# A change to a kernel

A Trainium2 kernel in raw Bass. Each change is traced through the code before it is run; then its result is given, and at the end why.

## The inputs

From the reference program:

~~~python
kernel_name = 'mk_adaln_d1_jaxref_r8_b3495e'
_drawn_inputs = setup_inputs
def setup_inputs(seed: int=0):
    np.random.seed(seed)
    _w = jnp.asarray
    def _L0_attn_setup():
        import jax, jax.numpy as jnp
        import numpy as np
        NUM_GROUPS = 8
        key = jax.random.key(seed)
        k1, k2, k3, k4 = jax.random.split(key, 4)
        B, S, D = (1, 512, 128)
        hidden_states = jax.random.normal(k1, (B, S, D), dtype=jnp.float32)
        Wq = jax.random.normal(k2, (D, D), dtype=jnp.float32) * D ** (-0.5)
        Wk = jax.random.normal(k3, (D, D), dtype=jnp.float32) * D ** (-0.5)
        Wv = jax.random.normal(k4, (D, D), dtype=jnp.float32) * D ** (-0.5)
        return {'hidden_states': hidden_states, 'Wq': Wq, 'Wk': Wk, 'Wv': Wv}
    _L0_attn_in = _L0_attn_setup()
    def _L0_ffn_setup():
        import jax, jax.numpy as jnp
        import numpy as np
        TOP_P = 0.3
        key = jax.random.key(seed)
        k1, k2, k3, k4 = jax.random.split(key, 4)
        B, S, D, H, E = (4, 512, 128, 128, 8)
        x = jax.random.normal(k1, (B, S, D), dtype=jnp.float32)
        gate_W = jax.random.normal(k2, (E, D), dtype=jnp.float32) / np.float32(np.sqrt(D))
        expert_W = jax.random.normal(k3, (E, H, D), dtype=jnp.float32) / np.float32(np.sqrt(D))
        out_W = jax.random.normal(k4, (D, H), dtype=jnp.float32) / np.float32(np.sqrt(H))
        return {'x': x, 'gate_W': gate_W, 'expert_W': expert_W, 'out_W': out_W}
    _L0_ffn_in = _L0_ffn_setup()
    _L0_c = _w((lambda *s: np.random.randn(*s).astype(np.float32) * 0.05)(1, 128))
    _L0_wmod = _w((lambda *s: np.random.randn(*s).astype(np.float32) * 0.05)(128, 6 * 128) * 128 ** (-0.5))
    _d = {'L0_attn_hidden_states': _L0_attn_in['hidden_states'], 'L0_attn_Wq': _L0_attn_in['Wq'], 'L0_attn_Wk': _L0_attn_in['Wk'], 'L0_attn_Wv': _L0_attn_in['Wv'], 'L0_ffn_gate_W': _L0_ffn_in['gate_W'], 'L0_ffn_expert_W': _L0_ffn_in['expert_W'], 'L0_ffn_out_W': _L0_ffn_in['out_W'], 'L0_c': _L0_c, 'L0_wmod': _L0_wmod}
    _x0 = _d['L0_attn_hidden_states']
    _d['L0_attn_hidden_states'] = jax.random.normal(jax.random.fold_in(jax.random.key(seed), 1), (1, 2048, 128), dtype=_x0.dtype)
    del _x0
    return _d
def setup_inputs(seed=0):
    import zlib
    import numpy as np
    out = dict(_drawn_inputs(seed))
    spreads = {}
    factors = {}
    for name, (base, spread) in spreads.items():
        noise = np.random.default_rng([zlib.crc32(name.encode()), seed]).standard_normal(out[name].shape)
        drawn = base * np.exp(spread * noise) if base else spread * noise
        out[name] = jnp.asarray(drawn.astype(out[name].dtype))
    for name, factor in factors.items():
        out[name] = (out[name] * factor).astype(out[name].dtype)
    return out
~~~

## The kernel

This version passes the check below. Parts that the changes do not touch are left out, as marked.

~~~python
from contextlib import ExitStack
import concourse.bass as bass
from concourse import mybir
F32 = mybir.dt.float32
BF16 = mybir.dt.bfloat16
ALU = mybir.AluOpType
ACT = mybir.ActivationFunctionType
AX = mybir.AxisListType
P = 128
S, D = 2048, 128
NH = 8
HD = D // NH
NE = 8
TOP_P = 0.3
EPS = 1e-5
GATE_FLOOR = 0.25
NT = S // P
TG = 4
GROUP = TG * P
NG = S // GROUP
# ... lines 21 to 101 stand in the diff
    last_batch = {n: b for b, (n, _) in enumerate(batches)}
    act_slot = {s: k for k, s in enumerate([s for s in steps if s[0] in IN_ACT_RING])}
    vec_slot = {s: k for k, s in enumerate([s for s in steps if s[0] in IN_VEC_RING])}
    diagonal = [b for b, (n, j) in enumerate(batches) if j >= TG * (n // 2)]
    def first_query(b):
        n, j = batches[b]
        return max(0, j - TG * (n // 2)) * P
    def masks_until(b):
        return sum(1 for d in diagonal if d <= b)
    with ExitStack() as ctx:
        def sb(name, shape, dt):
            return ctx.enter_context(nc.sbuf_tensor(name, shape, dt))
        def sem(name):
            return ctx.enter_context(nc.semaphore(name))
        act_ps = ctx.enter_context(nc.psum_tensor("act_ps", [P, ACT_RING, BANK], F32))
        vec_ps = ctx.enter_context(nc.psum_tensor("vec_ps", [P, VEC_RING, 2, BANK], F32))
        ctx_ps = ctx.enter_context(nc.psum_tensor("ctx_ps", [P, BANK], F32))
        x_sb = sb("x_sb", [P, NT, D], F32)
        w_sb = sb("w_sb", [P, 4, D], F32)
# ... lines 121 to 123 left out
        gate_w = sb("gate_w", [NE, D], F32)
        gate_w_t = sb("gate_w_t", [P, NE], F32)
        expert_w = sb("expert_w", [P, 2, D], F32)
        ffn_w = sb("ffn_w", [P, 2, D], F32)
        c_col = sb("c_col", [P, 1], F32)
        silu = sb("silu", [P, 4], F32)
        silu_wide = sb("silu_wide", [P, P], F32)
        wmod = sb("wmod", [P, 6, D], F32)
# ... lines 132 to 136 left out
        ident = sb("ident", [P, P], F32)
        ident_bf = sb("ident_bf", [P, P], BF16)
        mask = sb("mask", [P, P], BF16)
        ones = sb("ones", [P, P], F32)
        ones_row = sb("ones_row", [2, S], BF16)
        half_neg = sb("half_neg", [P, TG], F32)
        bn = sb("bn", [P, TG, 6], F32)
        mean_var = sb("mean_var", [P, 2, TG, 2], F32)
        var_eps = sb("var_eps", [P, 2, TG], F32)
        rstd = sb("rstd", [P, 2, TG], F32)
# ... lines 147 to 160 stand in the diff
        sum_inv = sb("sum_inv", [P, TG, HALF], F32)
        h2_t = sb("h2_t", [P, GROUP], F32)
        logits = sb("logits", [P, TG, NE], F32)
        top = sb("top", [P, TG], F32)
        shifted = sb("shifted", [P, TG, NE], F32)
# ... lines 166 to 169 left out
        flags = sb("flags", [P, TG, NE], F32)
        count = sb("count", [P, TG, 2], F32)
        expert_scale = sb("expert_scale", [P, TG, 2], F32)
        ffn_part = sb("ffn_part", [P, TG, D], F32)
        result = sb("result", [P, 2, TG, D], F32)
# ... lines 175 to 180 stand in the diff
        ones_in = sem("ones_in")
        act_filled = sem("act_filled")
        act_drained = sem("act_drained")
        vec_filled = sem("vec_filled")
        vec_drained = sem("vec_drained")
        vec_order = sem("vec_order")
        exp_c = sem("exp_c")
        silu_ready = sem("silu_ready")
        gates_ready = sem("gates_ready")
        wv_ready = sem("wv_ready")
        var_ready = sem("var_ready")
        rstd_ready = sem("rstd_ready")
        pool_order = sem("pool_order")
        norm_ready = sem("norm_ready")
# ... lines 195 to 202 stand in the diff
        pv_done = sem("pv_done")
        ctx_copied = sem("ctx_copied")
# ... lines 205 to 273 stand in the diff
                    sp.dma_start(out_tiles[:, TG * g:TG * g + TG, :], result[:, g % 2]).then_inc(out_stored[g], 16)
            for g in range(NG):
                sp.wait_ge(out_stored[g], 16)
        @block.gpsimd
        def _(pool):
            pool.memset(ident[:, :], 0.0).then_inc(const_ready, 1)
# ... lines 280 to 310 stand in the diff
                    q0 = first_query(b)
                    part = probs[:, b % PROB_BUFS, :, q0:q0 + P]
                    pool.wait_ge(act_drained, act_slot[step] + 1)
                    pool.affine_select(out=part, in_=part, compare_op=ALU.is_ge, fill=0.0, base=0,
                                       pattern=[[0, HALF], [1, P]], channel_multiplier=-1).then_inc(masked, 1)
        @block.scalar
# ... lines 317 to 323 stand in the diff
                    k = act_slot[step]
                    bank = act_ps[:, k % ACT_RING, :]
                    act.wait_ge(act_filled, k + 1)
                if step[0] == "scores":
                    _, b, e = step
                    q0 = first_query(b)
# ... lines 330 to 335 stand in the diff
                    act.copy(out_w_t[:, :], bank[:, 0:D])
                    drained(act.copy(gate_w_t[:, :], bank[:, D:D + NE]))
                elif step[0] == "norm_t":
                    g = step[1]
                    act.wait_ge(gates_ready, 1)
                    drained(act.activation(h_t[:, g * GROUP:(g + 1) * GROUP], bank, ACT.Identity,
                                           scale=mod_col[:, 2:3], bias=mod_col[:, 0:1]))
                elif step[0] == "project":
                    g = step[1]
                    act.wait_ge(vec_filled, vec_slot[step] + 1)
                    act.copy(piece[0][:, :, g * GROUP:(g + 1) * GROUP],
                             vec_ps[:, vec_slot[step] % VEC_RING]).then_inc(piece_ready[0], 1)
                elif step[0] == "values":
                    g = step[1]
                    act.wait_ge(const_ready, CONSTS["v_one"])
                    drained(act.copy(v_aug[:, TG * g:TG * g + TG, :, 0:HD],
                                     bank.rearrange("p (t h d) -> p t h d", t=TG, h=NH)))
# ... lines 353 to 360 stand in the diff
                    act.wait_ge(pv_done, last_batch[n] + 1)
                    if n >= 2:
                        act.wait_ge(vec_filled, vec_slot[("context_t", n - 2)] + 1)
                    act.copy(ctx_t[:, n % 2, :], ctx_ps[:, :]).then_inc(ctx_copied, 1)
                elif step[0] == "norm2_t":
                    g = step[1]
                    if g:
                        act.wait_ge(vec_filled, vec_slot[("ffn", g - 1)] + 1)
                    drained(act.activation(h2_t[:, :], bank, ACT.Identity,
                                           scale=mod_col[:, 3:4], bias=mod_col[:, 1:2]))
                elif step[0] == "logits":
# ... lines 372 to 374 left out
                    drained(act.copy(logits[:, :, :], bank[:, 0:TG * NE].rearrange("p (t e) -> p t e", t=TG)))
                elif step[0] == "gate":
# ... lines 377 to 380 left out
        def _(dve):
            chain = [0]
            def link(instruction):
                chain[0] += 1
                instruction.then_inc(vec_order, 1)
                dve.wait_ge(vec_order, chain[0])
            dve.wait_ge(exp_c, 1)
            link(dve.tensor_scalar(silu[:, 1:2], silu[:, 0:1], 1.0, None, ALU.add))
            link(dve.reciprocal(silu[:, 2:3], silu[:, 1:2]))
            link(dve.tensor_tensor(silu[:, 3:4], c_col[:, :], silu[:, 2:3], ALU.mult))
            dve.wait_ge(const_ready, CONSTS["ones"])
            dve.tensor_scalar(silu_wide[:, :], ones[:, :], silu[:, 3:4], None, ALU.mult).then_inc(silu_ready, 1)
            for step in steps:
                if step in vec_slot:
                    k = vec_slot[step]
                    banks = vec_ps[:, k % VEC_RING]
                    dve.wait_ge(vec_filled, k + 1)
# ... lines 398 to 405 stand in the diff
                        dve.wait_ge(x_in_sem[g], 16)
                    for t in range(TG):
                        instruction = dve.bn_stats(bn[:, t, :], x_sb[:, TG * g + t, :])
                    link(instruction)
                    for t in range(TG):
                        instruction = dve.bn_aggr(mean_var[:, k % 2, t, :], bn[:, t, :])
                    link(instruction)
# ... lines 413 to 416 left out
                elif step[0] in ("normalize", "normalize2"):
                    g = step[1]
                    k = norm_no[("stats" + step[0][9:], g)]
                    if k >= 2:
                        name, h = norms[k - 2]
                        dve.wait_ge(act_filled, act_slot[("norm" + name[5:] + "_t", h)] + 1)
# ... lines 423 to 426 left out
                elif step[0] == "modulation":
                    dve.tensor_copy(mod_col[:, 0:2], banks[:, 0, 0:2])
                    dve.tensor_scalar(mod_col[:, 2:4], banks[:, 0, 2:4], 1.0, None, ALU.add)
                    raw = banks[:, 1, 0:2 * D].rearrange("p (g d) -> p g d", g=2)
                    dve.tensor_copy(gate_raw[:, :, :], raw).then_inc(vec_drained, 1)
                    dve.wait_ge(vec_drained, k + 1)
                    link(dve.tensor_scalar(gate_sign[:, :, :], gate_raw[:, :, :], 0.0, 2.0, ALU.is_ge, ALU.mult))
                    link(dve.tensor_scalar(gate_sign[:, :, :], gate_sign[:, :, :], -1.0, None, ALU.add))
                    link(dve.scalar_tensor_tensor(gate_size[:, :, :], gate_raw[:, :, :], -1.0, gate_raw[:, :, :],
                                                  ALU.mult, ALU.max))
                    link(dve.scalar_tensor_tensor(gates[:, :, :], gate_size[:, :, :], GATE_FLOOR, gate_sign[:, :, :],
                                                  ALU.max, ALU.mult))
                    dve.wait_ge(act_drained, act_slot[("weights",)] + 1)
                    dve.tensor_tensor(wv_gated[:, :], w_t[:, 2, :], gates[:, 0, :],
                                      ALU.mult).then_inc(gates_ready, 1)
                elif step[0] == "expert_out":
                    dve.tensor_tensor(ffn_w[:, :, :], banks[:, 0, 0:2 * D].rearrange("p (e d) -> p e d", e=2),
                                      gates[:, 1:2, :].broadcast_to([P, 2, D]), ALU.mult).then_inc(vec_drained, 1)
                elif step[0] == "project":
# ... lines 446 to 465 stand in the diff
                    dve.tensor_tensor(pieces[:, :, 1, :], whole, pieces[:, :, 0, :],
                                      ALU.subtract).then_inc(max_ready, 1)
                    dve.wait_ge(max_ready, n + 1)
                elif step[0] == "context_t":
                    n = step[1]
                    g, first = n // 2, (n % 2) * HALF * HD
                    heads = banks[:, 0, :].rearrange("p (t h v) -> p t h v", t=TG, h=HALF)
                    link(dve.reciprocal(sum_inv[:, :, :], heads[:, :, :, HD]))
                    dve.tensor_tensor(ctx_norm[:, :, :].rearrange("p t (h d) -> p t h d", h=HALF),
                                      heads[:, :, :, 0:HD],
                                      sum_inv[:, :, :].unsqueeze(3).broadcast_to([P, TG, HALF, HD]),
                                      ALU.mult).then_inc(vec_drained, 1)
                    dve.wait_ge(vec_drained, k + 1)
                    part = x_sb[:, TG * g:TG * g + TG, first:first + HALF * HD]
                    link(dve.tensor_tensor(part, part, ctx_norm[:, :, :], ALU.add))
                elif step[0] == "gate":
                    g = step[1]
                    dve.wait_ge(act_drained, act_slot[("logits", g)] + 1)
# ... lines 484 to 496 left out
                elif step[0] == "ffn":
# ... lines 498 to 500 left out
                    flat = banks.rearrange("p b (t e d) -> p (b t) e d", t=TG // 2, e=2)
                    for t in range(TG):
                        instruction = dve.scalar_tensor_tensor(
                            ffn_part[:, t, :], flat[:, t, 0, :], expert_scale[:, t, 0:1], x_sb[:, TG * g + t, :],
                            ALU.mult, ALU.add)
                    link(instruction)
                    for t in range(TG):
                        instruction = dve.scalar_tensor_tensor(
                            result[:, g % 2, t, :], flat[:, t, 1, :], expert_scale[:, t, 1:2], ffn_part[:, t, :],
                            ALU.mult, ALU.add)
                        if t == TG - 2:
                            instruction.then_inc(vec_order, 1)
                            chain[0] += 1
                            dve.wait_ge(vec_order, chain[0])
# ... lines 515 to 520 stand in the diff
                    bank = act_ps[:, k % ACT_RING, :]
                    filled = act_filled
                    if k >= ACT_RING:
                        pe.wait_ge(act_drained, k - ACT_RING + 1)
                if step in vec_slot:
                    k = vec_slot[step]
                    banks = vec_ps[:, k % VEC_RING]
                    filled = vec_filled
                    if k >= VEC_RING:
                        pe.wait_ge(vec_drained, k - VEC_RING + 1)
                last = None
                if step[0] == "scores":
                    _, b, e = step
# ... lines 534 to 562 stand in the diff
                    n, j = batches[b]
                    g, q0 = n // 2, first_query(b)
                    pe.wait_ge(act_drained, act_slot[("scores", b, HALF - 1)] + 1)
                    if b in diagonal:
                        pe.wait_ge(masked, masks_until(b))
                    if j % TG == 0 and n % 2 == 0 and j // TG == g:
                        pe.wait_ge(act_drained, act_slot[("values", g)] + 1)
                    if j == 0 and n:
                        pe.wait_ge(ctx_copied, n)
                    for e in range(HALF):
                        last = pe.matmul(ctx_ps[VW * e:VW * e + VW, q0:], v_aug[:, j, HALF * (n % 2) + e, :],
# ... lines 574 to 579 stand in the diff
                    for w in range(3):
                        last = pe.transpose(bank[:, w * D:(w + 1) * D], w_sb[:, w, :], ident[:, :])
                elif step[0] == "ffn_weights":
                    pe.transpose(bank[:, 0:D], w_sb[:, 3, :], ident[:, :])
# ... lines 584 to 589 stand in the diff
                        last = pe.matmul(banks[:, 1, m * D:(m + 1) * D], silu_wide[:, :], wmod[:, s, :],
                                         start=True, stop=True)
                elif step[0] == "expert_out":
                    pe.wait_ge(expert_in, 16)
                    pe.wait_ge(act_drained, act_slot[("ffn_weights",)] + 1)
                    for m in range(2):
                        last = pe.matmul(banks[:, 0, m * D:(m + 1) * D], expert_w[:, m, :], out_w_t[:, :],
                                         start=True, stop=True)
                elif step[0] in ("norm_t", "norm2_t"):
                    m = norm_no[("stats" + step[0][4:-2], step[1])]
                    for t in range(TG):
                        pe.wait_ge(norm_ready, TG * m + t + 1)
                        last = pe.transpose(bank[:, t * P:(t + 1) * P], normed[:, m % 2, t, :], ident[:, :])
                elif step[0] == "project":
                    g = step[1]
                    pe.wait_ge(act_drained, act_slot[("norm_t", g)] + 1)
                    for qk in range(2):
                        last = pe.matmul(banks[:, qk, :], w_t[:, qk, :], h_t[:, g * GROUP:(g + 1) * GROUP],
                                         start=True, stop=True)
                elif step[0] == "values":
                    g = step[1]
                    pe.wait_ge(gates_ready, 1)
                    for t in range(TG):
                        last = pe.matmul(bank[:, t * D:(t + 1) * D], h_t[:, (TG * g + t) * P:(TG * g + t + 1) * P],
                                         wv_gated[:, :], start=True, stop=True)
                elif step[0] == "max_t":
                    n = step[1]
# ... lines 617 to 624 stand in the diff
                    for t in range(TG):
                        last = pe.transpose(banks[:, 0, t * P:(t + 1) * P], ctx_t[:, n % 2, t * P:(t + 1) * P],
                                            ident[:, :])
                elif step[0] == "logits":
                    g = step[1]
                    pe.wait_ge(act_drained, act_slot[("norm2_t", g)] + 1)
                    for t in range(TG):
                        last = pe.matmul(bank[:, t * NE:(t + 1) * NE], h2_t[:, t * P:(t + 1) * P], gate_w_t[:, :],
                                         start=True, stop=True)
                elif step[0] == "ffn":
                    g = step[1]
                    for t in range(TG):
                        last = pe.matmul(banks[:, t // 2, (t % 2) * 2 * D:(t % 2 + 1) * 2 * D],
                                         h2_t[:, t * P:(t + 1) * P], ffn_w[:, :, :].rearrange("p e d -> p (e d)"),
                                         start=True, stop=True)
                if last is not None:
                    last.then_inc(filled, 1)
_INS = ["L0_attn_hidden_states", "L0_attn_Wq", "L0_attn_Wk", "L0_attn_Wv", "L0_ffn_gate_W", "L0_ffn_expert_W",
        "L0_ffn_out_W", "L0_c", "L0_wmod"]
def kernel(**inputs):
# ... lines 645 to 649 left out
    for name in _INS:
        a = np.ascontiguousarray(inputs[name])
        arrays[f"in_{name}"] = a
        args.append(nc.dram_tensor(f"in_{name}", a.shape, mybir.dt.from_np(a.dtype), kind="ExternalInput").ap())
# ... lines 654 to 657 left out
~~~

## The check

Each version is built for the chip and then run in the instruction-level simulator with its race detector on. The run must end, and the outputs must be finite and agree with the reference within bounds. A version can fail by a data race, a semaphore race, a deadlock, NaN or inf, wrong values, a read of memory that it has not written, or a refusal by the build. The simulator fills memory that was never written with NaN and refuses most reads of bytes that still belong to an earlier tile.

## Change 1, to the kernel above

~~~diff
--- before.py
+++ after.py
@@ -21,81 +21,121 @@
 HALF = 4
 NI = 2 * NG
 VW = 32
-MAIN = 3 * HD
+PRODUCTS = [(0, 0), (0, 1), (0, 2), (1, 0), (1, 1), (1, 2), (2, 0)]
+NPR = len(PRODUCTS)
+ROWS = NPR * HD
+SHIFT_ROWS = 2
 SCORE_SCALE = HD ** -0.5
 MASKED = -(2.0 ** 100)
 ACT_RING, VEC_RING = 3, 2
 PROB_BUFS = 4
-PV_LAG = 2
 BANK = 512
-IN_ACT_RING = {"weights", "ffn_weights", "norm_t", "values", "max_t", "scores", "norm2_t", "logits"}
-IN_VEC_RING = {"modulation", "expert_out", "project", "maxima", "context_t", "ffn"}
+IN_ACT_RING = {"spread_q", "weights", "ffn_weights", "norm_t", "values", "max_t", "scores", "norm2_t", "logits"}
+IN_VEC_RING = {"spread_k", "modulation", "expert_out", "project", "maxima", "context_t", "ffn"}
 def item_batches():
     return [(n, j) for n in range(NI) for j in range(TG * (n // 2) + TG)]
+def score_width(n, j):
+    return GROUP - max(0, j - TG * (n // 2)) * P
+def maxima_width(n, i, c):
+    return min(BANK, (TG * (n // 2) + i + 1) * P - c * BANK)
+def prepare(g):
+    return [("stats", g), ("normalize", g), ("norm_t", g), ("project", g), ("values", g)]
 def plan():
-    steps = [("stats", 0), ("weights",), ("modulation",), ("normalize", 0), ("norm_t", 0), ("project", 0),
-             ("ffn_weights",), ("expert_out",), ("values", 0)]
     batches = item_batches()
-    first = {}
-    for b, (n, j) in enumerate(batches):
-        first.setdefault(n, b)
-    units = []
+    maxima = [[("maxima", n, i, e, c) for i in range(TG) for e in range(HALF // 2) for c in range(n // 2 + 1)]
+              for n in range(NI)]
+    order = [("stats", 0), ("constants",), ("weights",), ("modulation",), ("normalize", 0), ("norm_t", 0),
+             ("project", 0), ("stats", 1)]
+    for h in range(HALF):
+        order += [("spread_k", h), ("spread_q", h)]
+        if h % 2:
+            order += [m for m in maxima[0] if m[3] == h // 2]
+    order += [("max_sum", 0), ("normalize", 1), ("norm_t", 1), ("max_t", 0), ("project", 1)]
+    for h in range(HALF, NH):
+        order += [("spread_k", h), ("spread_q", h)]
+    order += [("values", 0), ("values", 1), ("ffn_weights",), ("expert_out",)]
+    def cost(s):
+        if s[0] == "scores":
+            w = score_width(*batches[s[1]])
+            return w / 2.4 + 3, w / 1.2 + 51, 200
+        if s[0] == "maxima":
+            w = maxima_width(s[1], s[2], s[4])
+            return w / 1.2 + 6 + (110 if s[4] == s[1] // 2 else 0), 2 * w * 1.042 + 65, 200
+        if s[0] == "probs_v":
+            return score_width(*batches[s[1]]) * 4 / 2.4 + 80, 0, 200
+        return {"context": (0, 480, 200), "context_t": (430, 850, 200), "stats2": (0, 1250, 1200),
+                "normalize2": (0, 1250, 200), "norm2_t": (430, 620, 200), "logits": (430, 230, 200),
+                "gate": (0, 1700, 200), "ffn": (1720, 1700, 200), "max_sum": (0, 350, 200),
+                "max_t": (220, 480, 2600), "stats": (0, 1250, 1200), "normalize": (0, 1250, 200),
+                "norm_t": (430, 620, 200), "project": (1710, 3300, 22000), "values": (860, 480, 200)}[s[0]]
+    on_act = {"scores", "context", "norm2_t", "logits", "max_t", "norm_t", "values", "normalize", "normalize2"}
+    maxima_stream = []
+    for n in range(1, NI):
+        maxima_stream += maxima[n] + [("max_sum", n), ("max_t", n)]
+        if n in (1, 3):
+            maxima_stream += prepare(n // 2 + 2)
+    streams = [[], maxima_stream, [("probs_v", b) for b in range(len(batches))],
+               [("scores", b, e) for b in range(len(batches)) for e in range(HALF)]]
+    done = {s: 0.0 for s in order}
+    done[("max_t", 0)] = 3000.0
+    last_batch = {n: b for b, (n, _) in enumerate(batches)}
+    now = {"pe": 0.0, "act": 0.0, "vec": 0.0}
+    drained = {"act": [0.0] * ACT_RING, "vec": [0.0] * VEC_RING}
+    def ready(s):
+        if s[0] == "scores":
+            needs = [("max_t", batches[s[1]][0])] + ([("probs_v", s[1] - PROB_BUFS)] if s[1] >= PROB_BUFS else [])
+        elif s[0] == "probs_v":
+            n, j = batches[s[1]]
+            needs = [("scores", s[1], HALF - 1)] + ([("context", n - 1)] if n and j == 0 else [])
+        elif s[0] == "maxima":
+            needs = [("project", s[1] // 2)]
+        else:
+            needs = [before[s]] if s in before else []
+        if any(m not in done for m in needs):
+            return None
+        late = 700 if s[0] == "probs_v" and j >= TG * (n // 2) else 0
+        return max([done[m] for m in needs] + [0.0]) + late
+    before = {}
     for n in range(NI):
-        g = n // 2
-        units.append([("maxima", n, i, e, c) for i in range(TG) for e in range(HALF // 2) for c in range(g + 1)])
-    def prepare(g):
-        return [[("stats", g)], [("normalize", g), ("norm_t", g)], [("project", g), ("values", g)]]
-    lead = 3
-    due = {n: max(0, first[n] - lead) for n in range(NI)}
-    queue = []
-    extra = {b: [] for b in range(len(batches) + 16)}
-    steps += sum(prepare(1), []) + units[0] + [("max_sum", 0), ("max_t", 0)]
-    at = {2: 0, 3: first[2]}
-    for g in range(2, NG):
-        for k, s in enumerate(prepare(g)):
-            extra[at[g] + k] += s
-    todo = [(n, u) for n in range(1, NI) for u in units[n]]
-    done = 0
-    needed = {n: sum(len(units[m]) for m in range(1, n + 1)) for n in range(1, NI)}
-    owed = 0.0
-    pending = []
-    for b, (n, j) in enumerate(batches):
-        for s in extra[b]:
-            steps.append(s)
-        rate = max([(needed[m] - done) / max(1, due[m] - b) for m in range(1, NI) if needed[m] > done] or [0])
-        owed += rate
-        take = []
-        while owed >= 1 - 1e-9 and done < len(todo):
-            m, u = todo[done]
-            if ("project", m // 2) not in steps:
-                break
-            take.append(u)
-            done += 1
-            owed -= 1
-            if done == needed[m]:
-                take += [("max_sum", m), ("max_t", m)]
-        k = (len(take) + 1) // 2
-        steps += [("scores", b, 0), ("scores", b, 1)] + take[:k] + [("scores", b, 2), ("scores", b, 3)] + take[k:]
-        steps += [s for s in pending if s[0] <= b and steps.extend(s[1])] and []
-        pending = [s for s in pending if s[0] > b]
-        if b >= PV_LAG:
-            steps.append(("probs_v", b - PV_LAG))
-            m, jj = batches[b - PV_LAG]
-            if jj == TG * (m // 2) + TG - 1:
-                pending += finish(m, b)
-    for b in range(len(batches) - PV_LAG, len(batches)):
-        steps.append(("probs_v", b))
-    pending += finish(NI - 1, len(batches))
-    for s in sorted(pending, key=lambda s: s[0]):
-        steps += s[1]
-    return steps
-def finish(n, b):
-    out = [(b, [("context", n)]), (b + 1, [("context_t", n)])]
-    if n % 2:
-        g = n // 2
-        out += [(b + 1, [("stats2", g)]), (b + 2, [("normalize2", g), ("norm2_t", g)]), (b + 3, [("logits", g)]),
-                (b + 4, [("gate", g)]), (b + 5, [("ffn", g)])]
-    return out
+        before[("max_sum", n)] = maxima[n][-1]
+        before[("max_t", n)] = ("max_sum", n)
+        before[("context", n)] = ("probs_v", last_batch[n])
+        before[("context_t", n)] = ("context", n)
+    for g in range(NG):
+        for chain in ([("context_t", 2 * g + 1), ("stats2", g), ("normalize2", g), ("norm2_t", g), ("logits", g),
+                       ("gate", g), ("ffn", g)], prepare(g)):
+            before |= dict(zip(chain[1:], chain[:-1]))
+    while any(streams):
+        options = []
+        for rank, stream in enumerate(streams):
+            if stream and (at := ready(stream[0])) is not None:
+                s = stream[0]
+                ring = "act" if s[0] in IN_ACT_RING else "vec" if s[0] in IN_VEC_RING else None
+                if ring:
+                    at = max(at, drained[ring][0])
+                options.append((max(at, now["pe"]), rank))
+        start, rank = min(options)
+        s = streams[rank].pop(0)
+        on_pe, taken, passes = cost(s)
+        if on_pe:
+            now["pe"] = start + on_pe
+        end = start + on_pe
+        if taken:
+            engine = "act" if s[0] in on_act else "vec"
+            now[engine] = end = max(now[engine], end + 100) + taken
+        if s[0] in IN_ACT_RING:
+            drained["act"] = drained["act"][1:] + [end + 60]
+        if s[0] in IN_VEC_RING:
+            drained["vec"] = drained["vec"][1:] + [end + 60]
+        done[s] = end + passes
+        order.append(s)
+        if s[0] == "probs_v" and last_batch[batches[s[1]][0]] == s[1]:
+            n = batches[s[1]][0]
+            streams[0] += [("context", n), ("context_t", n)]
+            if n % 2:
+                streams[0] += [("stats2", n // 2), ("normalize2", n // 2), ("norm2_t", n // 2), ("logits", n // 2),
+                               ("gate", n // 2), ("ffn", n // 2)]
+    return order
 def block_kernel(nc, x_in, wq_in, wk_in, wv_in, gate_w_in, expert_w_in, out_w_in, c_in, wmod_in, out):
     steps = plan()
     batches = item_batches()
@@ -147,14 +187,15 @@
         normed = sb("normed", [P, 2, TG, D], F32)
         h_t = sb("h_t", [P, S], F32)
         piece = [sb(f"piece{k}", [P, 2, S], BF16) for k in range(3)]
-        left = sb("left", [P, 2, 2, GROUP], F32)
+        left = sb("left", [P, 2, GROUP], F32)
         q_stack = sb("q_stack", [P, NH, S], BF16)
         k_stack = sb("k_stack", [P, NH, S], BF16)
         v_aug = sb("v_aug", [P, NT, NH, VW], F32)
-        part_max = sb("part_max", [P, 2, TG, 2, 2, NG], F32)
+        part_max = sb("part_max", [P, 2, TG, HALF, NG], F32)
         neg_max = sb("neg_max", [P, TG * HALF], F32)
-        max_piece = sb("max_piece", [P, 2, TG, 2, 2, 2], BF16)
-        max_row = sb("max_row", [8, 2, GROUP], BF16)
+        max_piece = sb("max_piece", [P, 2, TG, SHIFT_ROWS, HALF], BF16)
+        max_row = sb("max_row", [SHIFT_ROWS * HALF, 2, GROUP], BF16)
+        spread = sb("spread", [P, 2, 3, NH, NPR, HD], BF16)
         probs = sb("probs", [P, PROB_BUFS, HALF, GROUP], F32)
         ctx_t = sb("ctx_t", [P, 2, GROUP], F32)
         ctx_norm = sb("ctx_norm", [P, TG, HALF * HD], F32)
@@ -175,6 +216,7 @@
         scratch = nc.dram_tensor("piece_scratch", (3, 2, D, S), BF16, kind="Internal").ap()
         x_in_sem = [sem(f"x_in{g}") for g in range(NG)]
         w_in = sem("w_in")
+        c_loaded = sem("c_loaded")
         mod_in = sem("mod_in")
         expert_in = sem("expert_in")
         const_ready = sem("const_ready")
@@ -195,8 +237,7 @@
         piece_ready = [sem(f"piece_ready{k}") for k in range(3)]
         stored = [sem(f"stored{g}") for g in range(NG)]
         stored_lo = [sem(f"stored_lo{g}") for g in range(NG)]
-        main_in = [sem(f"main_in{g}") for g in range(NG)]
-        rest_in = [sem(f"rest_in{g}") for g in range(NG)]
+        stack_in = [sem(f"stack_in{g}") for g in range(NG)]
         max_ready = sem("max_ready")
         max_in = [sem(f"max_in{n}") for n in range(NI)]
         masked = sem("masked")
@@ -205,69 +246,44 @@
         shift_ready = sem("shift_ready")
         gate_exp = sem("gate_exp")
         out_stored = [sem(f"out_stored{g}") for g in range(NG)]
-        CONSTS = dict(ident=2, ident_bf=4, mask=6, ones=7, half_neg=8, ones_row=9, v_zero=10, v_one=11)
-        N_MAIN = 2 * 3 * 2
-        N_REST = 2 * (3 + 4)
+        CONSTS = dict(ident=2, ones=3, half_neg=4, ident_bf=6, mask=8, spread=9 + 2 * NPR, ones_row=10 + 2 * NPR, v_one=12 + 2 * NPR)
         norms = [s for s in steps if s[0] in ("stats", "stats2")]
         norm_no = {s: k for k, s in enumerate(norms)}
-        main_rows = [(0, 0), (0, 1), (1, 0)]
-        rest_rows = {0: [(1, 1), (0, 2), (2, 0)], 1: [(1, 1), (0, 2), (2, 0), (1, 2)]}
-        main_at = {0: 0, 1: 64}
-        rest_at = {0: MAIN + 2, 1: 0}
-        stack_rows = {0: 2 * MAIN + 2, 1: 64 + MAIN + 2}
         x_tiles = x_in.rearrange("b (t p) d -> p (b t) d", p=P)
         out_tiles = out.rearrange("b (t p) d -> p (b t) d", p=P)
         block = ctx.enter_context(nc.Block())
         @block.sync
         def _(sp):
-            sp.dma_start(x_sb[:, 0:TG, :], x_tiles[:, 0:TG, :]).then_inc(x_in_sem[0], 16)
-            sp.dma_start(c_col[:, :], c_in.rearrange("a d -> d a")).then_inc(mod_in, 16)
-            sp.dma_start(wmod[:, :, :], wmod_in.rearrange("d (s n) -> d s n", s=6)).then_inc(mod_in, 16)
-            for k, w in enumerate((wq_in, wk_in, wv_in, out_w_in)):
-                sp.dma_start(w_sb[:, k, :], w).then_inc(w_in, 16)
-            sp.dma_start(gate_w[:, :], gate_w_in).then_inc(w_in, 16)
-            sp.dma_start(expert_w[:, :, :], expert_w_in[0:2].rearrange("e h d -> h e d")).then_inc(expert_in, 16)
-            for g in range(1, NG):
+            for g in range(NG):
                 sp.dma_start(x_sb[:, TG * g:TG * g + TG, :],
                              x_tiles[:, TG * g:TG * g + TG, :]).then_inc(x_in_sem[g], 16)
             sp.wait_ge(const_ready, CONSTS["ones_row"])
-            for h in range(NH):
-                r = main_at[h % 2] + MAIN
-                sp.dma_start(k_stack[r:r + 2, h, :], ones_row[:, :]).then_inc(ones_in, 16)
-            def stack(qk, piece_no, row, odd, cols, done):
-                dst = (q_stack, k_stack)[qk][row:row + HD, odd::2, cols]
-                src = scratch[piece_no, qk, :, cols].rearrange("(e t p) c -> t p e c", t=2, p=HD)[odd]
-                sp.dma_start(dst, src).then_inc(done, 16)
+            sp.dma_start(k_stack[ROWS:ROWS + SHIFT_ROWS, :, :],
+                         ones_row[:, :].unsqueeze(1).broadcast_to([SHIFT_ROWS, NH, S])).then_inc(ones_in, 16)
             for step in steps:
-                if step[0] == "project":
+                if step[0] == "project" and step[1]:
                     g = step[1]
                     cols = slice(g * GROUP, (g + 1) * GROUP)
-                    for k in range(2):
+                    for k in range(3):
                         sp.wait_ge(piece_ready[k], g + 1)
                         sp.dma_start(scratch[k, :, :, cols].rearrange("a p c -> p a c"),
-                                     piece[k][:, :, cols]).then_inc(stored[g], 16)
+                                     piece[k][:, :, cols]).then_inc(stored[g] if k < 2 else stored_lo[g], 16)
                     sp.wait_ge(stored[g], 32)
-                    for odd in range(2):
-                        for r, pieces in enumerate(main_rows):
-                            for qk in range(2):
-                                stack(qk, pieces[qk], main_at[odd] + r * HD, odd, cols, main_in[g])
-                    sp.wait_ge(piece_ready[2], g + 1)
-                    sp.dma_start(scratch[2, :, :, cols].rearrange("a p c -> p a c"),
-                                 piece[2][:, :, cols]).then_inc(stored_lo[g], 16)
-                    sp.wait_ge(stored_lo[g], 16)
-                    for odd in range(2):
-                        for r, pieces in enumerate(rest_rows[odd]):
-                            for qk in range(2):
-                                stack(qk, pieces[qk], rest_at[odd] + r * HD, odd, cols, rest_in[g])
+                    lowest = [(r, qk) for r, pair in enumerate(PRODUCTS) for qk in range(2) if pair[qk] == 2]
+                    higher = [(r, qk) for r, pair in enumerate(PRODUCTS) for qk in range(2) if pair[qk] != 2]
+                    for r, qk in higher + lowest:
+                        if (r, qk) == lowest[0]:
+                            sp.wait_ge(stored_lo[g], 16)
+                        src = scratch[PRODUCTS[r][qk], qk, :, cols].rearrange("(h p) c -> p h c", p=HD)
+                        sp.dma_start((q_stack, k_stack)[qk][r * HD:(r + 1) * HD, :, cols],
+                                     src).then_inc(stack_in[g], 16)
                 elif step[0] == "max_t":
                     n = step[1]
                     g, first = n // 2, HALF * (n % 2)
                     sp.wait_ge(act_drained, act_slot[step] + 1)
-                    for odd in range(2):
-                        for a in range(2):
-                            r = main_at[odd] + MAIN + a
-                            sp.dma_start(q_stack[r:r + 1, first + odd:first + HALF:2, g * GROUP:(g + 1) * GROUP],
-                                         max_row[4 * odd + 2 * a:4 * odd + 2 * a + 2, n % 2, :]).then_inc(max_in[n], 16)
+                    for a in range(SHIFT_ROWS):
+                        sp.dma_start(q_stack[ROWS + a:ROWS + a + 1, first:first + HALF, g * GROUP:(g + 1) * GROUP],
+                                     max_row[HALF * a:HALF * (a + 1), n % 2, :]).then_inc(max_in[n], 16)
                 elif step[0] == "ffn":
                     g = step[1]
                     sp.wait_ge(vec_drained, vec_slot[step] + 1)
@@ -280,31 +296,43 @@
             pool.wait_ge(const_ready, 1)
             pool.affine_select(out=ident[:, :], in_=ident[:, :], compare_op=ALU.not_equal, fill=1.0, base=0,
                                pattern=[[-1, P]], channel_multiplier=1).then_inc(const_ready, 1)
-            pool.memset(ident_bf[:, :], 0.0).then_inc(const_ready, 1)
-            pool.wait_ge(const_ready, 3)
-            pool.affine_select(out=ident_bf[:, :], in_=ident_bf[:, :], compare_op=ALU.not_equal, fill=1.0, base=0,
-                               pattern=[[-1, P]], channel_multiplier=1).then_inc(const_ready, 1)
-            pool.memset(mask[:, :], 0.0).then_inc(const_ready, 1)
-            pool.wait_ge(const_ready, 5)
-            pool.affine_select(out=mask[:, :], in_=mask[:, :], compare_op=ALU.is_ge, fill=MASKED, base=0,
-                               pattern=[[-1, P]], channel_multiplier=1).then_inc(const_ready, 1)
             pool.memset(ones[:, :], 1.0).then_inc(const_ready, 1)
             pool.memset(half_neg[:, :], -0.5).then_inc(const_ready, 1)
-            pool.memset(ones_row[:, :], 1.0).then_inc(const_ready, 1)
-            pool.memset(v_aug[:, :, :, :], 0.0).then_inc(const_ready, 1)
-            pool.wait_ge(const_ready, CONSTS["v_zero"])
-            pool.memset(v_aug[:, :, :, HD:HD + 1], 1.0).then_inc(const_ready, 1)
             for step in steps:
                 if step[0] in ("stats", "stats2"):
                     k = norm_no[step]
+                    if k == 0:
+                        pool.wait_ge(const_ready, CONSTS["half_neg"])
                     pool.wait_ge(var_ready, k + 1)
                     pool.tensor_tensor(rstd[:, k % 2, :], var_eps[:, k % 2, :], half_neg[:, :],
                                        ALU.pow).then_inc(rstd_ready, 1)
+                elif step[0] == "constants":
+                    pool.memset(ident_bf[:, :], 0.0).then_inc(const_ready, 1)
+                    pool.wait_ge(const_ready, 5)
+                    pool.affine_select(out=ident_bf[:, :], in_=ident_bf[:, :], compare_op=ALU.not_equal, fill=1.0,
+                                       base=0, pattern=[[-1, P]], channel_multiplier=1).then_inc(const_ready, 1)
+                    pool.memset(mask[:, :], 0.0).then_inc(const_ready, 1)
+                    pool.wait_ge(const_ready, 7)
+                    pool.affine_select(out=mask[:, :], in_=mask[:, :], compare_op=ALU.is_ge, fill=MASKED, base=0,
+                                       pattern=[[-1, P]], channel_multiplier=1).then_inc(const_ready, 1)
+                    pool.memset(spread[:, :, :, :, :, :].rearrange("p a k h r d -> p (a k h r d)").bitcast(F32),
+                                0.0).then_inc(const_ready, 1)
+                    pool.wait_ge(const_ready, CONSTS["mask"] + 1)
+                    for r, pair in enumerate(PRODUCTS):
+                        for qk, k in enumerate(pair):
+                            part = spread[:, qk, k, :, r, :]
+                            pool.affine_select(out=part, in_=part, compare_op=ALU.not_equal, fill=1.0, base=0,
+                                               pattern=[[-HD, NH], [-1, HD]],
+                                               channel_multiplier=1).then_inc(const_ready, 1)
+                    pool.memset(ones_row[:, :], 1.0).then_inc(const_ready, 1)
+                    pool.memset(v_aug[:, :, :, :], 0.0).then_inc(const_ready, 1)
+                    pool.wait_ge(const_ready, CONSTS["v_one"] - 1)
+                    pool.memset(v_aug[:, :, :, HD:HD + 1], 1.0).then_inc(const_ready, 1)
                 elif step[0] == "project":
                     g = step[1]
                     cols = slice(g * GROUP, (g + 1) * GROUP)
                     pool.wait_ge(piece_ready[1], g + 1)
-                    pool.tensor_tensor(piece[2][:, :, cols], left[:, g % 2], piece[1][:, :, cols],
+                    pool.tensor_tensor(piece[2][:, :, cols], left[:, :, :], piece[1][:, :, cols],
                                        ALU.subtract).then_inc(piece_ready[2], 1)
                 elif step[0] == "scores" and step[2] == HALF - 1 and step[1] in diagonal:
                     b = step[1]
@@ -317,7 +345,13 @@
         def _(act):
             def drained(instruction):
                 instruction.then_inc(act_drained, 1)
-            act.wait_ge(mod_in, 32)
+            act.dma_start(c_col[:, :], c_in.rearrange("a d -> d a")).then_inc(c_loaded, 16)
+            act.dma_start(wmod[:, :, :], wmod_in.rearrange("d (s n) -> d s n", s=6)).then_inc(mod_in, 16)
+            for k, w in enumerate((wq_in, wk_in, wv_in, out_w_in)):
+                act.dma_start(w_sb[:, k, :], w).then_inc(w_in, 16)
+            act.dma_start(gate_w[:, :], gate_w_in).then_inc(w_in, 16)
+            act.dma_start(expert_w[:, :, :], expert_w_in[0:2].rearrange("e h d -> h e d")).then_inc(expert_in, 16)
+            act.wait_ge(c_loaded, 16)
             act.activation(silu[:, 0:1], c_col[:, :], ACT.Exp, scale=-1.0).then_inc(exp_c, 1)
             for step in steps:
                 if step in act_slot:
@@ -330,6 +364,8 @@
                     if b >= PROB_BUFS:
                         act.wait_ge(pv_done, b - PROB_BUFS + 1)
                     drained(act.activation(probs[:, b % PROB_BUFS, e, q0:], bank[:, q0:], ACT.Exp, scale=SCORE_SCALE))
+                elif step[0] == "spread_q":
+                    drained(act.copy(q_stack[0:ROWS, step[1], 0:GROUP], bank[0:ROWS, :]))
                 elif step[0] == "weights":
                     drained(act.copy(w_t[:, :, :], bank[:, 0:3 * D].rearrange("p (w n) -> p w n", w=3)))
                 elif step[0] == "ffn_weights":
@@ -353,8 +389,8 @@
                 elif step[0] == "max_t":
                     n = step[1]
                     if n >= 2:
-                        act.wait_ge(max_in[n - 2], 64)
-                    rows = bank.bitcast(BF16)[0:8, 0:GROUP]
+                        act.wait_ge(max_in[n - 2], 16 * SHIFT_ROWS)
+                    rows = bank.bitcast(BF16)[0:SHIFT_ROWS * HALF, 0:GROUP]
                     drained(act.copy(max_row[:, n % 2, :], rows))
                 elif step[0] == "context":
                     n = step[1]
@@ -398,8 +434,10 @@
                 if step[0] == "maxima":
                     _, n, i, e, c = step
                     width = min(BANK, (TG * (n // 2) + i + 1) * P - c * BANK)
-                    dve.tensor_reduce(part_max[:, n % 2, i, :, e, c], banks[:, :, 0:width], AX.X,
+                    dve.tensor_reduce(part_max[:, n % 2, i, 2 * e:2 * e + 2, c], banks[:, :, 0:width], AX.X,
                                       ALU.max).then_inc(vec_drained, 1)
+                elif step[0] == "spread_k":
+                    dve.tensor_copy(k_stack[0:ROWS, step[1], 0:GROUP], banks[0:ROWS, 0, :]).then_inc(vec_drained, 1)
                 elif step[0] in ("stats", "stats2"):
                     g, k = step[1], norm_no[step]
                     if step[0] == "stats":
@@ -446,20 +484,20 @@
                     g = step[1]
                     cols = slice(g * GROUP, (g + 1) * GROUP)
                     dve.wait_ge(piece_ready[0], g + 1)
-                    if g >= 2:
-                        dve.wait_ge(piece_ready[2], g - 1)
-                    dve.tensor_tensor(left[:, g % 2], banks, piece[0][:, :, cols],
+                    if g:
+                        dve.wait_ge(piece_ready[2], g)
+                    dve.tensor_tensor(left[:, :, :], banks, piece[0][:, :, cols],
                                       ALU.subtract).then_inc(vec_drained, 1)
                     dve.wait_ge(vec_drained, k + 1)
-                    dve.tensor_copy(piece[1][:, :, cols], left[:, g % 2]).then_inc(piece_ready[1], 1)
+                    dve.tensor_copy(piece[1][:, :, cols], left[:, :, :]).then_inc(piece_ready[1], 1)
                 elif step[0] == "max_sum":
                     n = step[1]
                     g = n // 2
                     dve.wait_ge(vec_drained, vec_slot[("maxima", n, TG - 1, HALF // 2 - 1, g)] + 1)
-                    link(dve.tensor_reduce(neg_max[:, :], part_max[:, n % 2, :, :, :, 0:g + 1].rearrange(
-                        "p i t e c -> p (i t e) c"), AX.X, ALU.max, negate=True))
-                    whole = neg_max[:, :].rearrange("p (i e) -> p i e", e=2)
-                    pieces = max_piece[:, n % 2].rearrange("p i t a e -> p (i t) a e")
+                    link(dve.tensor_reduce(neg_max[:, :], part_max[:, n % 2, :, :, 0:g + 1].rearrange(
+                        "p i e c -> p (i e) c"), AX.X, ALU.max, negate=True))
+                    whole = neg_max[:, :].rearrange("p (i e) -> p i e", e=HALF)
+                    pieces = max_piece[:, n % 2]
                     if n >= 2:
                         dve.wait_ge(act_filled, act_slot[("max_t", n - 2)] + 1)
                     link(dve.tensor_copy(pieces[:, :, 0, :], whole))
@@ -515,6 +553,9 @@
                     instruction.then_inc(vec_drained, 1)
         @block.tensor
         def _(pe):
+            def wait_spread(h):
+                pe.wait_ge(act_drained, act_slot[("spread_q", h)] + 1)
+                pe.wait_ge(vec_drained, vec_slot[("spread_k", h)] + 1)
             for step in steps:
                 if step in act_slot:
                     k = act_slot[step]
@@ -534,29 +575,32 @@
                     n, j = batches[b]
                     g, h, q0 = n // 2, HALF * (n % 2) + e, first_query(b)
                     if j == 0 and e == 0:
-                        pe.wait_ge(max_in[n], 64)
+                        pe.wait_ge(max_in[n], 16 * SHIFT_ROWS)
                         if n == 0:
-                            pe.wait_ge(ones_in, 16 * NH)
-                        pe.wait_ge(rest_in[g], 16 * N_REST)
-                    rows = stack_rows[h % 2]
+                            pe.wait_ge(ones_in, 16)
+                    rows = ROWS + SHIFT_ROWS
+                    if g == 0 and j == 0:
+                        wait_spread(h)
                     last = pe.matmul(bank[:, q0:], k_stack[0:rows, h, j * P:(j + 1) * P],
                                      q_stack[0:rows, h, g * GROUP + q0:(g + 1) * GROUP], start=True, stop=True)
                 elif step[0] == "maxima":
                     _, n, i, e, c = step
                     g = n // 2
                     tile = TG * g + i
-                    pe.wait_ge(main_in[g], 16 * N_MAIN)
+                    if g and i == 0:
+                        pe.wait_ge(stack_in[g], 16 * 2 * NPR)
                     width = min(BANK, (tile + 1) * P - c * BANK)
-                    for odd in range(2):
-                        h = HALF * (n % 2) + 2 * e + odd
-                        r = main_at[odd]
-                        last = pe.matmul(banks[:, odd, 0:width], q_stack[r:r + MAIN, h, tile * P:(tile + 1) * P],
-                                         k_stack[r:r + MAIN, h, c * BANK:c * BANK + width],
+                    for m in range(2):
+                        h = HALF * (n % 2) + 2 * e + m
+                        if g == 0 and i == 0:
+                            wait_spread(h)
+                        last = pe.matmul(banks[:, m, 0:width], q_stack[0:ROWS, h, tile * P:(tile + 1) * P],
+                                         k_stack[0:ROWS, h, c * BANK:c * BANK + width],
                                          start=True, stop=c < g)
                     if c == g:
                         pe.wait_ge(const_ready, CONSTS["mask"])
-                        for odd in range(2):
-                            last = pe.matmul(banks[:, odd, width - P:width], ident_bf[:, :], mask[:, :],
+                        for m in range(2):
+                            last = pe.matmul(banks[:, m, width - P:width], ident_bf[:, :], mask[:, :],
                                              start=False, stop=True)
                 elif step[0] == "probs_v":
                     b = step[1]
@@ -574,6 +618,14 @@
                                          probs[:, b % PROB_BUFS, e, q0:], start=(j == 0),
                                          stop=(j == TG * g + TG - 1))
                     filled = pv_done
+                elif step[0] in ("spread_q", "spread_k"):
+                    h, qk = step[1], int(step[0] == "spread_k")
+                    target = banks[:, 0, :] if qk else bank
+                    pe.wait_ge(const_ready, CONSTS["spread"])
+                    for m in range(3):
+                        pe.wait_ge(piece_ready[m], 1)
+                        last = pe.matmul(target[0:ROWS, :], spread[:, qk, m, h].rearrange("p r d -> p (r d)"),
+                                         piece[m][:, qk, 0:GROUP], start=m == 0, stop=m == 2)
                 elif step[0] == "weights":
                     pe.wait_ge(const_ready, CONSTS["ident"])
                     pe.wait_ge(w_in, 16 * 5)
@@ -584,6 +636,7 @@
                     last = pe.transpose(bank[:, D:D + NE], gate_w[:, :], ident[0:NE, 0:NE])
                 elif step[0] == "modulation":
                     pe.wait_ge(silu_ready, 1)
+                    pe.wait_ge(mod_in, 16)
                     for m, s in enumerate((0, 3, 1, 4)):
                         pe.matmul(banks[:, 0, m:m + 1], wmod[:, s, :], silu[:, 3:4], start=True, stop=True)
                     for m, s in enumerate((2, 5)):
@@ -617,8 +670,8 @@
                     pe.wait_ge(max_ready, n + 1)
                     rows = bank.bitcast(BF16)
                     for i in range(TG):
-                        last = pe.transpose(rows[0:8, i * P:(i + 1) * P],
-                                            max_piece[:, n % 2, i].rearrange("p t a e -> p (t a e)"), ident_bf[:, :])
+                        last = pe.transpose(rows[0:SHIFT_ROWS * HALF, i * P:(i + 1) * P],
+                                            max_piece[:, n % 2, i].rearrange("p a e -> p (a e)"), ident_bf[:, :])
                 elif step[0] == "context_t":
                     n = step[1]
                     pe.wait_ge(ctx_copied, n + 1)
~~~

### Trace

1. Hunks in order.
- `PRODUCTS` has seven pairs, so `ROWS` = 112 and `SHIFT_ROWS` = 2; `spread_q` joins the act ring and `spread_k` the vec ring; `plan()` becomes a greedy simulation of four streams.
- `left` shrinks; `part_max`, `max_piece` and `max_row` change layout; `spread` is new.
- `c_loaded` and `stack_in` are added; `main_in` and `rest_in` go; `CONSTS` is renumbered.
- SP loads all of x first and sends groups 1 to 3 through scratch; the weight loads move to the ACT queue.
- Pool gets the `constants` step, ACT and DVE the spread copies, and PE the spread matmuls and new waits.

2. Constants. Pool's order is ident memset, select (2), ones (3), half_neg (4), ident_bf memset 5, select 6, mask 7 and 8, spread memset 9, fourteen selects 23, ones_row 24, v_aug zero 25, v_one 26. `CONSTS` gives spread 9+14 = 23, ones_row 24, v_one 26, and `CONSTS["v_one"] - 1` = 25. All increments come from Pool, and the in-place selects wait 1, 5, 7 and 9, each being the full count up to their memset. All agree.

3. Is there a cycle through the `constants` step? Pool does stats 0 first: it waits half_neg = 4, already issued, then `var_ready` from DVE. DVE's first waits are `exp_c` and ones = 3, both before that point. PE `weights` needs ident = 2. Pool then reaches `constants` with no outside wait, and project 0 after it. No cycle.

4. Spread contents. `part` is `[P, 8, 16]` with value p - 16h - d; where that is zero, 1.0 is filled. Column r*16+d of `spread[:, qk, k, h]` selects row 16h+d of piece k where `PRODUCTS[r][qk] == k`, otherwise zero. The three matmuls accumulate with start at m = 0 and stop at m = 2, so every row is one bf16 piece value plus zeros, and the cast to bf16 is exact. For g >= 1 the DMA puts `scratch[PRODUCTS[r][qk], qk]` in rows r*16, heads by "(h p) c -> p h c": the same layout. lhsT is [128, 112], rhs [128, 512], output one bank. Legal.

5. Do the pieces exist at the first spread? PE waits `piece_ready[m] >= 1` for all three. Pool's subtract increments `piece_ready[2]` in project 0, before any spread step in `order`. Written before read.

6. Stack readers. maxima(0) waits `wait_spread(h)` at i = 0; `plan` puts the e = 0 units after h = 1 and e = 1 after h = 3. maxima(1) uses heads 4 to 7, spread in the fixed prefix. Scores with g = 0 wait at j = 0. For g >= 1, maxima waits `16 * 2 * NPR` = 224, and SP issues 14 DMAs of 16 = 224. Is a score of group 1 covered, which has no stack wait of its own? Its `max_t` follows maxima of n = 2, whose PE wait came earlier on the same queue; n = 3 likewise. Columns of c < g were waited for by earlier groups for the same heads. Covered.

7. Rows 112 and 113. The ones DMA adds 16 and PE waits 16. `max_t` issues two DMAs per n, so 32 = `16 * SHIFT_ROWS`. Source rows 4a..4a+3 come from the "p a e -> p (a e)" transpose, so a is the piece and e the head: the destination is `first:first+HALF`. `part_max[..., 2e:2e+2, c]` takes two results for heads 2e+m, matching `h = HALF*(n%2)+2*e+m`. The `(i e)` merge has strides 16 and 4 over 4 entries, legal. Values agree.

8. `left` with one buffer. At g = 1 DVE waits `piece_ready[2] >= 1`, so Pool's read in project 0 is over; Pool had itself waited `piece_ready[1]`, so DVE's own copy from `left` is over too. At g = 3 the wait is 3, the same chain. This closes the reuse.

9. Moved loads. ACT waits `c_loaded` 16 before Exp; DVE reads `c_col` behind `exp_c`, transitively ordered. `wmod` has only PE as reader, now with `mod_in` 16. `w_in` gets five DMAs and PE waits 80. `expert_in` is still waited. No reader is left bare.

10. SP. lowest = (2,1) and (6,0); `stored_lo` is waited at the first of them, after the twelve higher ones, which follow `stored` = 32 for pieces 0 and 1. DRAM reads are behind their writes. Group 0 no longer uses scratch, and no reader needs it.

11. Does the new order put a waited-for step later? scores(b) needs `probs_v(b-4)` in `ready`; `probs_v` needs scores(b,3) and context(n-1). values(2) and values(3) stand in the maxima stream before max_t(4) and max_t(6), so `probs_v` has them. context_t(n-2) and ffn(g-1) come first in the FIFO streams[0]. Ring waits point to earlier slots, since all engines walk one list, and each ring's drain is done by one engine in slot order.

12. Two-deep norm buffers: normalize k waits for the norm transpose of k-2. Prefix: stats 0, normalize 0, stats 1, normalize 1. Later, stats 2/3 and stats2 form two FIFO chains. One trouble would be two stats2 steps inside one prepare chain; these are at least sixteen batches apart for groups 0 and 1, while the three prepare steps to norm_t are short in the model. Not executed exactly, but not indicated.

13. `plan()` as Python: every step type in the streams has a cost; `j` is only evaluated for `probs_v`; stats has no `before` entry and is ready at once. Some head is always ready, so `min(options)` has an entry.

14. Space, in bytes. spread is 2*3*8*7*16*2 = 10752, left drops 4096, so growth is 6656. Printed tensors: x, weights, gate/expert/ffn, silu and wmod 16436; ident to rstd 5872; normed, h_t, pieces, left 40960; stacks and v_aug 81920; part_max to max_row 2752; spread 10752; probs 32768; ctx_t to shifted 7504; flags to result 6336. That gives 205300. The unprinted w_t, wv_gated, out_w_t, gate tensors, mod_col and gate scratch come to about 7.0 KB by their uses, so near 212.3 KB against about 212,800. It appears to fit, narrowly; the unprinted lines keep it from being certain.

15. PSUM stays 3+4+1 = 8 banks. Engine partition starts are 0; the DMA writes at 112 are disjoint from the copies into rows 0 to 111.

16. Weighing: no fault found. The riskiest new access is the read of `q_stack`/`k_stack` for group 0, closed by `wait_spread`, and for later groups by `stack_in` 224. The remaining risk is the tight SBUF sum. The forecast is a pass.

Verdict before the run: it passes the check (chance of passing: 80 in 100).

### Result

The version passed the check.

## Why change 1 passed

A near version failed with a data race:

~~~text
RaceCondition: Single-core race (core 0)
READ(half_neg) without proper synchronization with prior op WRITE(half_neg) which is Pool instruction #9, but this READ is only synchronized with Pool instructions through #8.
Prior Instruction I-168 :  PL Memset out=[dt.float32@half_neg_set:[[4, 128], [1, 4]]] mode=Const constant=3204448256  update:S[const_ready]++1
Current Instruction I-170 :  PL TensorTensor wait:S[var_ready]>=1 out=[dt.float32@rstd_set:[[8, 128], [1, 4]]] in=[dt.float32@var_eps_set:[[8, 128], [1, 4]], dt.float32@half_neg_set:[[4, 128], [1, 4]]] op=AluOpType.pow  update:S[rstd_ready]++1
Prior Instruction Traceback:
  File 
~~~

From that version to this one:

~~~diff
--- before.py
+++ after.py
@@ -302,4 +302,6 @@
                 if step[0] in ("stats", "stats2"):
                     k = norm_no[step]
+                    if k == 0:
+                        pool.wait_ge(const_ready, CONSTS["half_neg"])
                     pool.wait_ge(var_ready, k + 1)
                     pool.tensor_tensor(rstd[:, k % 2, :], var_eps[:, k % 2, :], half_neg[:, :],
~~~

The change moves Pool's later constant setup into `constants`, which `plan()` places after `("stats", 0)`. Before, Pool waited `CONSTS["v_zero"]` (10) ahead of its step loop, a count that covered `half_neg`'s 8. That wait has moved behind the first `pow`.

What keeps the read right now is `if k == 0:` with `pool.wait_ge(const_ready, CONSTS["half_neg"])`, count 4. All increments up to 4 are Pool's own, in order, so 4 means the `half_neg` memset has completed.

The near version lacks exactly these two lines. Its message names I-168, the memset of `half_neg_set` that updates `const_ready`, and I-170, the `pow` waiting only `var_ready>=1`. It says the read is synchronized through Pool #8, not #9. Likely #8 is the `ones` memset, since DVE waits `CONSTS["ones"]` (3) before it can raise `var_ready`.

The rule comes from the message: program order on Pool does not count as ordering. The Trainium skill's GPSIMD page gives stale reads for partitions a different core wrote. Both operands here span 128 partitions, so each core likely reads its own bytes; harm on a chip is not run.

Later `pow` steps need no repeat: the wait already stands ahead of them on Pool.

The trace in hindsight. The forecast was right. Steps 2 and 3 come nearest to deciding it: step 2 counts half_neg as 4, and step 3 quotes the wait ("it waits half_neg = 4, already issued") but only to rule out a cycle. The trace never asks what the moved `v_zero` wait had protected, so the real risk is passed over, and step 16 names another access as riskiest.

Step 15 is false in "Engine partition starts are 0": the `probs_v` matmuls write `ctx_ps[VW * e:VW * e + VW, q0:]`, starting at 0, 32, 64 and 96; the new spread accesses do start at 0.

Step 10 is false in "lowest = (2,1) and (6,0)" and in "the twelve higher ones": `PRODUCTS[5]` is `(1, 2)`, so `lowest` is (2,1), (5,1) and (6,0), behind eleven higher ones. Its conclusion stands, since all three come after the `stored_lo` wait. The counts 23, 24, 26, 224 and 32 and the printed 205300 bytes hold on recount. Step 14 rested partly on left-out lines and step 12 on a guess; the passing run settles the space and ordering doubts for the simulator.

To carry over. When Pool setup code is moved past a step that reads an earlier Pool constant, list the waits that move with it and check that each remaining Pool read still has a wait or an explicit drain that covers its own producer, since a wait routed through another engine may cover only earlier writes.
